# A change to a kernel

A Trainium2 kernel in Tile. Each change is traced through the code before it is run; then its result is given, and at the end why.

## The inputs

From the reference program:

~~~python
kernel_name = 'mk_adaln_d1_jaxref_r4_6d898b'
~~~

The reference program's inputs, by name, type and shape:

~~~text
L0_attn_x: float32 [2, 2048, 256]
L0_attn_qkv_w: float32 [768, 256]
L0_attn_qkv_b: float32 [768]
L0_attn_proj_w: float32 [256, 256]
L0_attn_proj_b: float32 [256]
L0_ffn_gate_w: float32 [8, 256]
L0_ffn_gate_b: float32 [8]
L0_ffn_expert_bias: float32 [8]
L0_ffn_w1: float32 [8, 256, 1024]
L0_ffn_b1: float32 [8, 1024]
L0_ffn_w2: float32 [8, 1024, 256]
L0_ffn_b2: float32 [8, 256]
L0_c: float32 [2, 256]
L0_wmod: float32 [256, 1536]
~~~

## The kernel

This version passes the check below.

~~~python
from contextlib import ExitStack
import numpy as np
import concourse.bass as bass
import concourse.tile as tile
from concourse import mybir
from concourse.bass import ds, ts
from concourse.masks import make_identity
from concourse._compat import with_exitstack
F32 = mybir.dt.float32
F32R = mybir.dt.float32r
I32 = mybir.dt.int32
AF = mybir.ActivationFunctionType
ALU = mybir.AluOpType
AX = mybir.AxisListType
NOSYNC = mybir.DependencyInfo(mybir.DependencyClass.NoSync, mybir.DependencyReason.DATA)
PSUM = bass.MemoryType.PSUM
DRAM = bass.MemoryType.DRAM
P = 128
B, N, C = 2, 2048, 256
H, D = 16, 16
NC2 = C // P
QB = 512
NQB = N // QB
TB = QB // P
NKT = N // P
NG = 4
KD = D + 1
KS = 3 * D
E, FF = 8, 1024
EP = 32
NF = FF // P
NTOK = B * N
NTT = NTOK // P
NEARLY = NTOK - 2 * QB
SOME = -(-(NEARLY // P - 2 * E + 1) // 2)
LEFT = (NTT + E - 1 - 2 * SOME) // 2
PAIRS = LEFT
SINGLES = (NTT + E - 1 - 2 * SOME + E) // 2 - LEFT
W1ROW = NC2 * FF + NF
W2ROW = NF * C + C
NOBODY = 2.0 * NTOK
EPS = 1e-5
SCALE = D**-0.5
SKEW = 5
FASTU = 29
LATE = 2
POOL_W1 = 0
POOL_W2 = 1
UPF = 4
POOL_H = 0
QUIET = 2
QUIET_TO = 13
WAIT = 4
LEAD = 18
@with_exitstack
def adaln_block_kernel(ctx: ExitStack, tc: tile.TileContext, d: dict, out: bass.AP):
    nc = tc.nc
    def dram(shape, name):
        return dpool.tile(shape, F32, tag=name, name=name)
    dpool = ctx.enter_context(tc.tile_pool(name="scratch", bufs=1, space=DRAM))
    kd = [dram([H, 2, D // 2, 2, N], f"kd{b}") for b in range(B)]
    qd = [dram([H, 2, D // 2, 2, N], f"qd{b}") for b in range(B)]
    vd = [dram([NG, P, NKT, 4 * KD], f"vd{b}") for b in range(B)]
    hx = [dram([n, 2 * C], f"hx{n}") for n in (NEARLY, NTOK)]
    perm = dram([E * NTOK + P, 1], "perm")
    const = ctx.enter_context(tc.tile_pool(name="const", bufs=1))
    def ctile(shape, name, dtype=F32, pool=const):
        return pool.tile(shape, dtype, tag=name, name=name)
    cT = ctile([P, NC2, B], "cT")
    nc.sync.dma_start(out=cT, in_=d["cT"])
    ident = ctile([P, P], "ident")
    make_identity(nc, ident)
    mhalf = ctile([P, TB], "mhalf")
    nc.gpsimd.memset(mhalf, -0.5)
    xsrc = d["x"].rearrange("(i t p) c -> i p t c", t=TB, p=P)
    mods = ctile([P, 2, NC2, B], "mods")
    sb_row = [ctile([P, C], f"sb{b}") for b in range(B)]
    cb_row = [ctile([P, C], f"cb{b}") for b in range(B)]
    gapb = [ctile([P, C], f"gapb{b}") for b in range(B)]
    gb0 = ctile([P, C], "gb0")
    gbd = ctile([P, C], "gbd")
    cum = ctile([P, E], "cum")
    nc.gpsimd.memset(cum, 0.0)
    gw = ctile([P, NC2, EP], "gw")
    gbias = ctile([P, 2, E], "gbias")
    ebase = ctile([P, E], "ebase")
    tri = ctile([P, P], "tri")
    ones = ctile([P, P], "ones")
    nc.gpsimd.memset(ones, 1.0)
    tokid = ctile([P, NTT], "tokid")
    rev = ctile([P, E], "rev")
    ap_ = ctx.enter_context(tc.tile_pool(name="attn_w", bufs=1))
    wk1 = ctx.enter_context(tc.tile_pool(name="work1", bufs=1))
    wk2 = ctx.enter_context(tc.tile_pool(name="work2", bufs=2))
    wk3 = ctx.enter_context(tc.tile_pool(name="work3", bufs=3))
    wk4 = ctx.enter_context(tc.tile_pool(name="work4", bufs=4))
    ptp = ctx.enter_context(tc.tile_pool(name="pt", bufs=8))
    ps_s = ctx.enter_context(tc.tile_pool(name="ps_s", bufs=3, space=PSUM))
    ps_m = ctx.enter_context(tc.tile_pool(name="ps_m", bufs=3, space=PSUM))
    ps_av = ctx.enter_context(tc.tile_pool(name="ps_av", bufs=1, space=PSUM))
    ps_w = ctx.enter_context(tc.tile_pool(name="ps_w", bufs=1, space=PSUM))
    prep = ExitStack()
    pr1 = prep.enter_context(tc.tile_pool(name="prep1", bufs=1))
    pr2 = prep.enter_context(tc.tile_pool(name="prep2", bufs=2))
    def atile(shape, name, dtype=F32):
        return ap_.tile(shape, dtype, tag=name, name=name)
    start_turn = [0]
    starting = ["wsmsmsm"]
    def wtile(name, shape=(P, QB)):
        if starting[0]:
            start_turn[0] += 1
            tag = starting[0][start_turn[0] % len(starting[0])]
            pool = {"w": ps_w, "s": ps_s, "m": ps_m}[tag]
        else:
            pool, tag = ps_w, "w"
        return pool.tile(list(shape), F32, tag=tag, name=name)
    av = ps_av.tile([P, QB], F32, tag="av", name="av")
    nc.vector.memset(av, 0.0)
    def ptile(shape, name, dtype=F32):
        return pr1.tile(shape, dtype, tag=name, name=name)
    wqk = [ptile([P, NC2, 4, P], f"wqk{i}", F32R) for i in range(2)]
    bqk = ptile([P, 4], "bqk")
    wv = [ptile([P, NC2, C], f"wv{i}", F32R) for i in range(2)]
    vtmp = ptile([P, NG, TB, 4, KD], "vtmp")
    pwg = [atile([P, NC2, C], f"pwg{b}") for b in range(B)]
    kst = [atile([P, 2, N], f"kst{i}", F32R) for i in range(2)]
    vst = [atile([P, NKT, 4, KD], f"vst{i}") for i in range(2)]
    qst = [atile([P, 2, 2, QB], f"qst{i}", F32R) for i in range(3)]
    nmx = atile([P, P], "nmx")
    for i in range(2):
        nc.vector.memset(qst[i].bitcast(F32), 0.0)
        nc.gpsimd.memset(kst[i].bitcast(F32), 1.0)
    wcol = wk1.tile([P, NC2, 2 * C], F32, tag="T", name="wcol")
    wsrc = d["wmod"].rearrange("(k p) m -> p k m", p=P)
    nc.scalar.dma_start(out=wcol, in_=wsrc[:, :, 0 : 2 * C])
    xin, css, exps, rotated = {}, {}, [], []
    def load_x(i, key, pool=wk3, tag="x"):
        xin[key] = pool.tile([P, TB, C], F32, tag=tag, name="x")
        one = nc.sync.dma_start(out=xin[key], in_=xsrc[i])
        if exps:
            tc.add_manual_dep(one.ins, exps[0].name, NOSYNC, reason="order")
    def load_cs(blk, to=None):
        if to is None:
            to = pr2.tile([P, 2, QB], F32, tag="cs", name="cs")
        css[blk] = to
        nc.sync.dma_start(out=css[blk], in_=d["cs"][:, :, ts(blk, QB)])
    load_x(0, ("x", 0))
    wqk32 = pr2.tile([P, NC2, 4, P], F32, tag="t0", name="wqk32")
    nc.scalar.dma_start(out=wqk32, in_=d["wqk"])
    load_cs(0)
    nc.sync.dma_start(out=bqk, in_=d["bqk"])
    load_x(1, ("x", 1))
    spare = wk1.tile([P, 2 * TB, C], F32, tag="dd", name="spare")
    wv32 = spare[:, 0:NC2]
    load_cs(1, spare[:, TB:].rearrange("p (r a) c -> p r (a c)", r=2))
    load_x(2, ("x", 2))
    load_cs(2)
    nc.sync.dma_start(out=wv32, in_=d["wv"])
    def split(dst, src, eng):
        nc.scalar.copy(dst[0], src)
        eng.tensor_tensor(dst[1], src, dst[0].bitcast(F32), ALU.subtract)
    sc = ctile([P, NC2, B], "sc")
    nc.scalar.activation(sc, cT, AF.Exp, scale=-1.0)
    nc.vector.tensor_scalar_add(sc, sc, 1.0)
    nc.vector.reciprocal(sc, sc)
    nc.vector.tensor_mul(sc, cT, sc)
    pm = wtile("pm", (P, 2, NC2, B))
    for i in range(2):
        for ch in range(NC2):
            for k in range(NC2):
                nc.tensor.matmul(
                    pm[:, i, ch, :], wcol[:, k, ds(i * C + ch * P, P)], sc[:, k, :],
                    start=(k == 0), stop=(k == NC2 - 1),
                )
    nc.vector.tensor_copy(mods[:, 0], pm[:, 0])
    nc.vector.tensor_scalar_add(mods[:, 1], pm[:, 1], 1.0)
    def mod_rows():
        wrow = wk1.tile([P, NC2, 4 * C], F32, tag="dd", name="wrow")
        nc.sync.dma_start(out=wrow, in_=wsrc[:, :, 2 * C :])
        pw = pr2.tile([P, NC2, C], F32, tag="hi", name="pw")
        nc.sync.dma_start(out=pw, in_=d["pw"])
        tmp = pr2.tile([P, 4, C], F32, tag="t0", name="tmp")
        tmp2 = pr2.tile([P, 2, C], F32, tag="t1", name="tmp2")
        pb = tmp[:, 3, :]
        nc.sync.dma_start(out=pb, in_=d["pb"].partition_broadcast(P))
        vbT = ptile([P, NC2], "vbT")
        nc.sync.dma_start(out=vbT, in_=d["vbT"])
        scb = wk1.tile([P, NC2, B, P], F32, tag="T", name="scb")
        nc.gpsimd.tensor_copy(scb, sc.unsqueeze(3).to_broadcast([P, NC2, B, P]))
        vbb = tmp2[:, 0, :].rearrange("p (k n) -> p k n", k=NC2)
        nc.gpsimd.tensor_copy(vbb, vbT.unsqueeze(2).to_broadcast([P, NC2, P]))
        for dst, name in ((gw, "gw"), (tri, "tri"), (tokid, "tokid")):
            nc.sync.dma_start(out=dst, in_=d[name])
        for dst, name in ((ebase, "ebase"), (rev, "rev")):
            nc.sync.dma_start(out=dst, in_=d[name].partition_broadcast(P))
        nc.sync.dma_start(out=gbias[:, 0, :], in_=d["gate_b"].partition_broadcast(P))
        nc.sync.dma_start(out=gbias[:, 1, :], in_=d["expert_bias"].partition_broadcast(P))
        yield
        for b in range(B):
            for kind in range(4):
                pg = wtile("pg", (P, C))
                for k in range(NC2):
                    nc.tensor.matmul(
                        pg, scb[:, k, b, :], wrow[:, k, ts(kind, C)],
                        start=(k == 0), stop=(k == NC2 - 1),
                    )
                if kind in (0, 3):
                    g = tmp[:, 0, :] if kind == 0 else (gb0, gbd)[b]
                    sgn = tmp[:, 1, :]
                    mag = tmp[:, 2, :]
                    nc.scalar.copy(g, pg)
                    nc.vector.tensor_scalar(sgn, g, 0.0, None, ALU.is_ge)
                    nc.gpsimd.tensor_scalar(sgn, sgn, 2.0, -1.0, ALU.mult, ALU.add)
                    nc.vector.scalar_tensor_tensor(mag, g, -1.0, g, ALU.mult, ALU.max)
                    nc.vector.scalar_tensor_tensor(g, mag, 0.25, sgn, ALU.max, ALU.mult)
                    if kind == 0:
                        nc.gpsimd.tensor_tensor(
                            pwg[b], pw, g.unsqueeze(1).to_broadcast([P, NC2, C]), ALU.mult
                        )
                        nc.gpsimd.tensor_tensor(gapb[b], pb, g, ALU.mult)
                        yield
                        pv = wtile("pv", (P, C))
                        for k in range(NC2):
                            nc.tensor.matmul(
                                pv, vbb[:, k, :], pwg[b][:, k, :],
                                start=(k == 0), stop=(k == NC2 - 1),
                            )
                        nc.vector.tensor_tensor(gapb[b], gapb[b], pv, ALU.add)
                elif kind == 1:
                    nc.scalar.copy(sb_row[b], pg)
                else:
                    nc.scalar.activation(cb_row[b], pg, AF.Identity, bias=1.0)
                yield
        nc.gpsimd.tensor_tensor(gbd, gbd, gb0, ALU.subtract)
        nobody = tmp2[:, 1, :]
        nc.gpsimd.memset(nobody, NOBODY)
        nc.sync.dma_start(
            out=perm[0 : E * NTOK, :].rearrange("(p r) o -> p (r o)", p=P), in_=nobody
        )
        nc.sync.dma_start(out=perm[E * NTOK :, :], in_=nobody[:, 0:1])
    scattered = {}
    def scatter(key, **args):
        one = nc.gpsimd.indirect_dma_start(**args).ins
        for other in scattered.setdefault(key, []):
            tc.declare_no_dep(one, other, reason="different rows")
        scattered[key].append(one)
    load_x(3, ("x", 3), wk1, "T")
    split(wqk, wqk32, nc.vector)
    def stats(src):
        st = wk2.tile([P, TB, 6], F32, tag="st", name="st")
        mv = wk2.tile([P, TB, 2], F32, tag="mv", name="mv")
        rstd = wk2.tile([P, TB], F32, tag="rstd", name="rstd")
        shift = wk2.tile([P, TB], F32, tag="shift", name="shift")
        for t in range(TB):
            nc.vector.bn_stats(st[:, t, :], src(t))
            nc.vector.bn_aggr(mv[:, t, :], st[:, t, :])
            yield
        nc.gpsimd.tensor_scalar(rstd, mv[:, :, 1], EPS, None, ALU.add)
        nc.gpsimd.tensor_tensor(rstd, rstd, mhalf, ALU.pow)
        nc.vector.scalar_tensor_tensor(
            shift, mv[:, :, 0], -1.0, rstd, ALU.mult, ALU.mult
        )
        yield
        return shift, rstd
    def hat(eng, dst, src, shift, rstd, t):
        if eng is nc.scalar:
            eng.activation(
                dst, src, AF.Identity, bias=shift[:, t : t + 1], scale=rstd[:, t : t + 1]
            )
        else:
            eng.tensor_scalar(
                dst, src, rstd[:, t : t + 1], shift[:, t : t + 1], ALU.mult, ALU.add
            )
    def layernorm1(b, key, h, engines, lo):
        x = xin.pop(key)
        shift, rstd = yield from stats(lambda t: x[:, t, :])
        for t in range(TB):
            hat(engines[t], x[:, t, :], x[:, t, :], shift, rstd, t)
            if t % 2:
                yield
        yield
        for ch in range(NC2):
            p = wtile("ln_t")
            for t in range(TB):
                nc.tensor.transpose(p[:, ts(t, P)], x[:, t, ts(ch, P)], ident)
            h32 = ptp.tile([P, QB], F32, tag="pt", name="h32")
            nc.scalar.activation(
                h32, p, AF.Identity,
                bias=mods[:, 0, ch, b : b + 1], scale=mods[:, 1, ch, b : b + 1],
            )
            split([part[:, ch, :] for part in h], h32, lo)
            yield
        yield
    PRODUCTS = [(l, m, k) for l, m in ((0, 0), (1, 0), (0, 1)) for k in range(NC2)]
    def rope(h, kind, blk, dst, eng):
        cs = css[blk]
        parts = []
        for eo in range(2):
            p = wtile("qk")
            for n, (l, m, k) in enumerate(PRODUCTS):
                nc.tensor.matmul(
                    p, wqk[l][:, k, 2 * kind + eo, :], h[m][:, k, :],
                    start=(n == 0), stop=(n == len(PRODUCTS) - 1),
                )
            t = pr2.tile([P, 2, QB], F32, tag=f"t{eo}", name="t")
            bias = bqk[:, 2 * kind + eo : 2 * kind + eo + 1]
            if eng is nc.vector:
                for trig in range(2):
                    eng.scalar_tensor_tensor(
                        t[:, trig, :], p, bias, cs[:, trig, :], ALU.add, ALU.mult
                    )
            else:
                nc.scalar.activation(t[:, 0, :], p, AF.Identity, bias=bias)
                for trig in (1, 0):
                    eng.tensor_tensor(t[:, trig, :], t[:, 0, :], cs[:, trig, :], ALU.mult)
            parts.append(t)
            yield
        r, o = parts
        eng.tensor_tensor(r[:, 0, :], r[:, 0, :], o[:, 1, :], ALU.subtract)
        rotated.append(eng.tensor_tensor(r[:, 1, :], r[:, 1, :], o[:, 0, :], ALU.add).ins)
        yield
        hi = pr2.tile([P, 2, QB], F32R, tag="hi", name="hi")
        nc.scalar.copy(hi, r)
        yield
        eng.tensor_tensor(r, r, hi.bitcast(F32), ALU.subtract)
        for l, part in enumerate((hi.bitcast(F32), r)):
            nc.sync.dma_start(out=dst[:, l, :, :, ts(blk, QB)], in_=part)
            yield
    def values(b, h, blk):
        for half in range(2):
            p = wtile("v", (P, 2, C))
            for t in range(2):
                for n, (l, m, k) in enumerate(PRODUCTS):
                    nc.tensor.matmul(
                        p[:, t, :], h[m][:, k, ts(2 * half + t, P)], wv[l][:, k, :],
                        start=(n == 0), stop=(n == len(PRODUCTS) - 1),
                    )
            for t in range(2):
                nc.scalar.copy(
                    vtmp[:, :, 2 * half + t, :, 0:D],
                    p[:, t, :].rearrange("p (g j d) -> p g j d", g=NG, j=4),
                )
            yield
        nc.sync.dma_start(
            out=vd[b][:, :, ts(blk, TB), :].rearrange("g p t c -> p g (t c)"),
            in_=vtmp.rearrange("p g t j d -> p g (t j d)"),
        )
        yield
    def load_k(b, g, cols=slice(0, N)):
        k = kst[(b * NG + g) % 2]
        for j in range(2):
            s = kd[b].rearrange("h l d e n -> h l (d e) n")[4 * g + j : 4 * g + 4 : 2, :, :, cols]
            for i, l in enumerate((0, 0, 1)):
                (nc.scalar if "m" in starting[0] and j else nc.sync).dma_start(
                    out=k[ds(64 * j + D * i, D), :, cols].bitcast(F32),
                    in_=s[:, l].rearrange("p e n -> e p n"),
                )
    def load_v(b, g, tiles=slice(0, NKT)):
        nc.sync.dma_start(
            out=vst[(b * NG + g) % 2].rearrange("p t j d -> p t (j d)")[:, tiles],
            in_=vd[b][g][:, tiles],
        )
    def load_q(u):
        b, g, qb = units[u]
        for j in range(2):
            s = qd[b].rearrange("h l d e n -> h l (d e) n")[
                4 * g + j : 4 * g + 4 : 2, :, :, ts(qb, QB)
            ]
            for i, l in enumerate((0, 1, 0)):
                (nc.scalar if "m" in starting[0] and j else nc.sync).dma_start(
                    out=qst[u % 3][ds(64 * j + D * i, D), j].bitcast(F32),
                    in_=s[:, l].rearrange("p e n -> e p n"),
                )
    units = [(b, g, qb) for b in range(B) for g in range(NG) for qb in range(NQB)]
    NU = len(units)
    mxs = {}
    before = []
    paced = {}
    DVE, ACT = nc.vector.engine, nc.scalar.engine
    def queue(one):
        if before:
            tc.add_manual_dep(one.ins, before[0].name, NOSYNC, reason="order")
        before[:] = [one.ins]
    HEADS = [(0, 0), (0, 1), (1, 0), (1, 1)]
    def max_mm(u, s, c):
        q, k = qst[u % 3], kst[u // NQB % 2]
        kc, qt = s // 4, s % 4
        p, j = HEADS[c]
        pm = ps_m.tile([P, QB], F32, tag="m", name="pm")
        one = nc.tensor.matmul(
            pm, q[0 : P - 1, j, p, ts(qt, P)], k[0 : P - 1, p, ts(kc, QB)],
            start=True, stop=True,
        )
        queue(one)
        paced[DVE] = nc.vector.tensor_reduce(
            mxs[u][:, 2 * j + p, qt, kc : kc + 1], pm, AX.X, ALU.max
        ).ins
    def gather_max(u):
        nc.vector.tensor_reduce(
            nmx[:, 0:16].unsqueeze(2), mxs.pop(u).rearrange("p c t k -> p (c t) k"),
            AX.X, ALU.max, negate=True,
        )
    def set_shift(u):
        p = wtile("mt", (P, P))
        nc.tensor.transpose(p, nmx, ident)
        nt = wk2.tile([16, P], F32R, tag="nt", name="nt")
        nc.vector.tensor_copy(nt, p[0:16, :])
        nc.sync.dma_start(
            out=qst[u % 3][P - 1 : P]
            .bitcast(F32)
            .rearrange("o j p (t n) -> o (j p t) n", n=P),
            in_=nt.bitcast(F32),
        )
    def score(T, c):
        u, i = divmod(T, NKT)
        q, k = qst[u % 3], kst[u // NQB % 2]
        p, j = HEADS[c]
        pool, tag = (ps_m, "m") if c == 3 and T >= NU * NKT - LEAD + LATE else (ps_s, "s")
        s = pool.tile([P, QB], F32, tag=tag, name="s")
        one = nc.tensor.matmul(
            s, k[:, p, ts(i, P)], q[:, j, p, :], start=True, stop=True
        )
        queue(one)
        pt = ptp.tile([P, QB], F32, tag="pt", name="pt")
        one = nc.scalar.activation(pt, s, AF.Exp, scale=SCALE)
        paced[ACT] = one.ins
        if not exps:
            exps.append(one.ins)
        return pt
    def weigh(u, i, pts):
        v = vst[u // NQB % 2]
        for c in (1, 2, 3, 0):
            one = nc.tensor.matmul(
                av[ds(c * 32, KD), :], v[:, i, c, :], pts[c],
                start=(i == 0), stop=(i == NKT - 1),
            )
            queue(one)
    atts = {}
    def normalize(u, ot):
        b, g, qb = units[u]
        if g == 0:
            atts[b, qb] = wk4.tile([P, TB, C], F32, tag="att", name="att")
        yield
        p = wtile("ot_t", (P, TB, P))
        for t in range(TB):
            nc.tensor.transpose(p[:, t, :], ot[:, ts(t, P)], ident)
        pv = p.rearrange("p t (j r) -> p t j r", j=4)
        rec = wk2.tile([P, TB, 4], F32, tag="rec", name="rec")
        nc.vector.reciprocal(rec, pv[:, :, :, D])
        nc.vector.tensor_tensor(
            atts[b, qb][:, :, ts(g, 4 * D)].rearrange("p t (j d) -> p t j d", j=4),
            pv[:, :, :, 0:D],
            rec.unsqueeze(3).to_broadcast([P, TB, 4, D]),
            ALU.mult,
        )
        yield
    def transposed(src, copy):
        T = wk1.tile([P, NC2, QB], F32, tag="T", name="T")
        for ch in range(NC2):
            p = wtile("T_t")
            for t in range(TB):
                nc.tensor.transpose(p[:, ts(t, P)], src(t)[:, ts(ch, P)], ident)
            copy(T[:, ch, :], p)
            yield
        return T
    def finish_block(b, qb, fast):
        i = b * NQB + qb
        small = nc.vector if fast else nc.gpsimd
        load_x(i, ("r", i))
        yield
        xg = xin.pop(("r", i))
        gp = gapb[b].unsqueeze(1).to_broadcast([P, TB, C])
        nc.gpsimd.tensor_tensor(xg, xg, gp, ALU.add)
        att = atts.pop((b, qb))
        aT = yield from transposed(lambda t: att[:, t, :], nc.scalar.copy)
        dd = wk1.tile([P, TB, 2 * C], F32, tag="dd", name="dd")
        for half in range(2):
            p = wtile("po", (P, 2, C))
            for t in range(2):
                for k in range(NC2):
                    nc.tensor.matmul(
                        p[:, t, :], aT[:, k, ts(2 * half + t, P)], pwg[b][:, k, :],
                        start=(k == 0), stop=(k == NC2 - 1),
                    )
            nc.vector.tensor_tensor(
                dd[:, ts(half, 2), C:], p, xg[:, ts(half, 2), :], ALU.add
            )
            yield
        shift, rstd = yield from stats(lambda t: dd[:, t, C:])
        h2 = dd[:, :, 0:C]
        for t in range(TB):
            hat(small, h2[:, t, :], dd[:, t, C:], shift, rstd, t)
            if t % 2:
                yield
        small.tensor_tensor(h2, h2, cb_row[b].unsqueeze(1).to_broadcast([P, TB, C]), ALU.mult)
        yield
        small.tensor_tensor(h2, h2, sb_row[b].unsqueeze(1).to_broadcast([P, TB, C]), ALU.add)
        yield
        yield
        for rows in hx:
            if (i + 1) * QB <= rows.shape[0]:
                nc.sync.dma_start(
                    out=rows[ts(i, QB), :].rearrange("(t p) c -> p t c", p=P), in_=dd
                )
        hT = yield from transposed(lambda t: h2[:, t, :], nc.scalar.copy)
        shape = [P, TB, E]
        p = wtile("gate", (P, P))
        for k in range(NC2):
            for t in range(TB):
                nc.tensor.matmul(
                    p[ds(t * EP, EP), :], gw[:, k, :], hT[:, k, ts(t, P)],
                    start=(k == 0), stop=(k == NC2 - 1),
                )
        gT = wk1.tile([P, P], F32, tag="T", name="gT")
        nc.scalar.copy(gT, p)
        yield
        p = wtile("gate_t", (P, TB, EP))
        nc.tensor.transpose(p.rearrange("p t e -> p (t e)"), gT, ident)
        lg = wk2.tile(shape, F32, tag="lg", name="lg")
        mask = wk2.tile(shape, F32, tag="mask", name="mask")
        best = wk2.tile([P, TB], F32, tag="best", name="best")
        bb = best.unsqueeze(2).to_broadcast(shape)
        for k in range(2):
            nc.vector.tensor_tensor(
                lg, lg if k else p[:, :, 0:E], gbias[:, k, :].unsqueeze(1).to_broadcast(shape), ALU.add
            )
        nc.vector.tensor_reduce(best, lg, AX.X, ALU.max)
        nc.vector.tensor_tensor(lg, lg, bb, ALU.is_equal)
        nc.vector.tensor_tensor(lg, lg, rev.unsqueeze(1).to_broadcast(shape), ALU.mult)
        nc.vector.tensor_reduce(best, lg, AX.X, ALU.max)
        nc.vector.tensor_tensor(mask, lg, bb, ALU.is_equal)
        cm = wk2.tile(shape, F32, tag="cm", name="cm")
        small.tensor_copy(cm[:, 0, :], cum)
        for t in range(TB):
            small.tensor_tensor(
                cm[:, t + 1, :] if t + 1 < TB else cum, cm[:, t, :], mask[:, t, :], ALU.add
            )
        yield
        p = wtile("rank", shape)
        nc.tensor.matmul(
            p.rearrange("p t e -> p (t e)"), tri, mask.rearrange("p t e -> p (t e)"),
            start=True, stop=False,
        )
        nc.tensor.matmul(
            p.rearrange("p t e -> p (t e)"), ones, cm.rearrange("p t e -> p (t e)"),
            start=False, stop=True,
        )
        nc.vector.tensor_tensor(lg, p, ebase.unsqueeze(1).to_broadcast(shape), ALU.add)
        nc.vector.tensor_tensor(lg, lg, mask, ALU.mult)
        nc.vector.tensor_reduce(best, lg, AX.X, ALU.add)
        row = wk2.tile([P, TB], I32, tag="row", name="row")
        nc.vector.tensor_copy(row, best)
        yield
        for t in range(TB):
            scatter(
                "perm", out=perm[:, :],
                out_offset=bass.IndirectOffsetOnAxis(ap=row[:, t : t + 1], axis=0),
                in_=tokid[:, i * TB + t : i * TB + t + 1], in_offset=None,
            )
        yield
    moe = {}
    def open_moe():
        prep.close()
        for name, bufs in (("m1", 1), ("m2", 2), ("m4", 4), ("m7", 7)):
            moe[name] = ctx.enter_context(tc.tile_pool(name=name, bufs=bufs))
        for name, n in (
            ("some", NTT), ("all", NTT), ("odd", NTT // 2), ("slot", NTT), ("enum", 2 * E)
        ):
            moe[name] = mtile([P, n], name)
            nc.sync.dma_start(out=moe[name], in_=d[name].partition_broadcast(P))
        moe["upto"] = mtile([P, 2 * E, 2 * E], "upto")
        nc.sync.dma_start(
            out=moe["upto"].rearrange("p e f -> p (e f)"), in_=d["upto"].partition_broadcast(P)
        )
        moe["part"] = mtile([P, 1], "part")
        nc.sync.dma_start(out=moe["part"], in_=d["part"])
    def mtile(shape, name, dtype=F32):
        return moe["m1"].tile(shape, dtype, tag=name, name=name)
    def tables(pairs, singles, lim, rows):
        ng, ns = pairs + singles, 2 * pairs + singles
        tt, red = nc.vector.tensor_tensor, nc.vector.tensor_reduce
        K = E if lim == "some" else 2 * E
        space = wk1.tile([P, NC2 * QB], F32, tag="T", name="space")
        used = [0]
        def room(shape):
            n = int(np.prod(shape[1:]))
            part = space[:, ds(used[0], n)]
            used[0] += n
            return part if len(shape) == 2 else part.rearrange("p (a b) -> p a b", b=shape[2])
        big = room([P, 2 * E * NTT])
        def summed(shape, vec, by, op, to):
            n = shape[1] * shape[2]
            part = big[:, 0:n].rearrange("p (a b) -> p a b", b=shape[2])
            tt(part, vec, by, op)
            red(to, part, AX.X, ALU.add)
        def over(vec, n):
            return vec.unsqueeze(2).to_broadcast([P, vec.shape[1], n])
        def under(vec, n):
            return vec.unsqueeze(1).to_broadcast([P, n, vec.shape[1]])
        p = wtile("cnt", (P, E))
        nc.tensor.matmul(p, ones, cum, start=True, stop=True)
        cnt, left = room([P, E]), room([P, E])
        nc.vector.tensor_copy(cnt, p)
        summed([P, E, NTT], over(cnt, NTT), under(moe[lim], E), ALU.is_gt, left)
        if "taken" not in moe:
            moe["taken"] = mtile([P, E], "taken")
            nc.vector.memset(moe["taken"], 0.0)
        taken = moe["taken"]
        tt(left, left, taken, ALU.subtract)
        yield
        number, end, base, where = (room([P, K]) for _ in range(4))
        half = number[:, 0:E]
        summed([P, E, NTT // 2], over(left, NTT // 2), under(moe["odd"], E), ALU.is_gt, half)
        nc.vector.tensor_copy(where[:, 0:E], taken)
        if K > E:
            nc.vector.scalar_tensor_tensor(number[:, E:], half, -2.0, left, ALU.mult, ALU.add)
            nc.vector.scalar_tensor_tensor(where[:, E:], half, 2.0, taken, ALU.mult, ALU.add)
        summed([P, K, K], under(number, K), moe["upto"][:, 0:K, 0:K], ALU.mult, end)
        tt(base, end, number, ALU.subtract)
        enum, slot = moe["enum"][:, 0:K], moe["slot"][:, 0:ng]
        nc.vector.scalar_tensor_tensor(where, enum, float(NTT), where, ALU.mult, ALU.add)
        nc.vector.scalar_tensor_tensor(where, base, -2.0, where, ALU.mult, ALU.add)
        yield
        oh = room([P, ng, K])
        ge = big[:, 0 : ng * K].rearrange("p (a b) -> p a b", b=K)
        tt(oh, over(slot, K), under(base, ng), ALU.is_ge)
        tt(ge, over(slot, K), under(end, ng), ALU.is_ge)
        tt(oh, oh, ge, ALU.subtract)
        first, row, te = room([P, ng]), room([P, ns]), room([P, ng])
        summed([P, ng, K], oh, under(where, ng), ALU.mult, first)
        nc.vector.scalar_tensor_tensor(first, slot, 2.0, first, ALU.mult, ALU.add)
        tiles = row[:, 0 : 2 * pairs].rearrange("p (n g) -> p n g", g=2)
        nc.vector.tensor_copy(tiles[:, :, 0], first[:, 0:pairs])
        nc.vector.tensor_scalar(tiles[:, :, 1], first[:, 0:pairs], 1.0, None, ALU.add)
        if singles:
            nc.vector.tensor_copy(row[:, 2 * pairs :], first[:, pairs:])
        tt(row, row, ident[:, 0:ns], ALU.mult)
        rowp = room([P, 1])
        red(rowp, row, AX.X, ALU.add)
        irow = mtile([P, 1], "irow", I32)
        nc.vector.tensor_copy(irow, rowp)
        who = mtile([P, P], "who")
        read = nc.gpsimd.indirect_dma_start(
            out=who, out_offset=None, in_=perm.rearrange("(r p) o -> r (p o)", p=P),
            in_offset=bass.IndirectOffsetOnAxis(ap=irow, axis=0),
        ).ins
        summed([P, ng, K], oh, under(enum, ng), ALU.mult, te)
        iw = mtile([P, ng], f"iw{lim}", I32)
        nc.vector.tensor_scalar(iw, te, float(P), moe["part"], ALU.mult, ALU.add)
        if lim == "some":
            for bound in (end, base):
                nc.vector.tensor_scalar(bound, bound, float(ng), None, ALU.min)
            tt(base, end, base, ALU.subtract)
            nc.vector.scalar_tensor_tensor(taken, base, 2.0, taken, ALU.mult, ALU.add)
        else:
            empty = room([P, ng])
            red(empty, oh, AX.X, ALU.add)
            nc.vector.tensor_scalar(empty, empty, -NOBODY, NOBODY, ALU.mult, ALU.add)
        yield
        p = wtile("who_p", (P, P))
        nc.tensor.transpose(p, who, ident)
        tok = room([P, ns])
        nc.vector.tensor_copy(tok, p[:, 0:ns])
        if lim == "all":
            tiles = tok[:, 0 : 2 * pairs].rearrange("p (n g) -> p n g", g=2)
            tt(tiles, tiles, over(empty[:, 0:pairs], 2), ALU.add)
            tt(tok[:, 2 * pairs :], tok[:, 2 * pairs :], empty[:, pairs:], ALU.add)
        iin = mtile([P, ns], f"iin{lim}", I32)
        nc.vector.tensor_scalar(iin, tok, float(NTOK - 1), None, ALU.min)
        iout = mtile([P, ns], f"iout{lim}", I32)
        nc.vector.tensor_copy(iout, tok)
        in_b1 = mtile([P, ns], f"in_b1{lim}")
        nc.vector.tensor_scalar(in_b1, tok, float(N), None, ALU.is_ge)
        yield
        for i in range(ng):
            cols = range(2 * i, 2 * i + 2) if i < pairs else range(pairs + i, pairs + i + 1)
            groups.append((iw[:, i : i + 1], cols, iin, iout, in_b1, rows, read))
    outd = out.rearrange("b n c -> (b n) c")
    groups = []
    w1s, w2s, xs, xTs, hhs, w1p, w2p = {}, {}, {}, {}, {}, {}, {}
    def fetch(s):
        iw, cols, iin, _, _, rows, read = groups[s]
        xs[s] = []
        for i in cols:
            xs[s].append(moe["m7"].tile([P, 2 * C], F32, tag="xr", name="xr"))
            last = nc.gpsimd.indirect_dma_start(
                out=xs[s][-1], out_offset=None, in_=rows[:, :],
                in_offset=bass.IndirectOffsetOnAxis(ap=iin[:, i : i + 1], axis=0),
            ).ins
        w1s[s] = moe["m2"].tile([P, W1ROW], F32, tag="ew1", name="ew1")
        w2s[s] = moe["m2"].tile([P, W2ROW], F32, tag="ew2", name="ew2")
        for w, src, other in (
            (w1s[s], d["ew1"], read), (w2s[s], d["ew2"], last)
        ):
            with tc.issue_after(last if s else other):
                nc.gpsimd.indirect_dma_start(
                    out=w, out_offset=None, in_=src,
                    in_offset=bass.IndirectOffsetOnAxis(ap=iw, axis=0),
                )
    spare_w2 = [qst[i].rearrange("p j i q -> p (j i q)") for i in (2, 0)]
    def exact(s):
        return UPF if s and len(groups[s][1]) == 2 else 0
    def low(eng, dst, src, high):
        eng.tensor_tensor(dst, src, high.bitcast(F32), ALU.subtract)
    def split_w1(s):
        n = exact(s)
        if not n:
            return
        parts = [
            kst[1][:, i, ds(s % 2 * N // 2, NC2 * n * P)].rearrange("p (k m) -> p k m", k=NC2)
            for i in range(2)
        ]
        w = w1s[s][:, 0 : NC2 * FF].rearrange("p (k m) -> p k m", k=NC2)[:, :, FF - n * P :]
        for k in range(NC2):
            nc.scalar.copy(parts[0][:, k], w[:, k])
            low(nc.gpsimd if k < POOL_W1 else nc.vector, parts[1][:, k], w[:, k], parts[0][:, k])
        w1p[s] = parts
    def split_w2(s):
        w, wh = w2s[s], spare_w2[s % 2]
        wl = []
        for i in range(NF * C // QB):
            part = ts(i, QB)
            nc.scalar.copy(wh[:, part], w[:, part])
            wl.append(ptp.tile([P, QB], F32R, tag="pt", name="wl"))
            low(nc.gpsimd if i < POOL_W2 else nc.vector, wl[i], w[:, part], wh[:, part])
        w2p[s] = wh, wl
    def turn(s):
        g = len(xs[s])
        p = ps_s.tile([P, NC2, g, P], F32, tag="s", name="xT_p")
        for h in range(g):
            for k in range(NC2):
                nc.tensor.transpose(p[:, k, h, :], xs[s][h][:, ts(k, P)], ident)
        p = p.rearrange("p k g n -> p k (g n)")
        n = exact(s)
        parts = [qst[1][:, s % 2, i, :].rearrange("p (k m) -> p k m", k=NC2) for i in range(2)]
        xT = None
        if n < NF:
            xT = moe["m2"].tile([P, NC2, g * P], F32, tag="xT", name="xT")
            nc.vector.tensor_copy(xT, p)
        if n:
            nc.scalar.copy(parts[0], p)
            low(nc.vector, parts[1], xT if n < NF else p, parts[0])
        xTs[s] = xT, parts
    def up(s):
        g, w, (xT, (xh, xl)) = len(xs[s]), w1s.pop(s), xTs.pop(s)
        n = exact(s)
        wh, wl = w1p.pop(s, (None, None))
        hh = kst[0][:, s % 2, 0 : NF * g * P].rearrange("p (f n) -> p f n", f=NF)
        hl = [wk4.tile([P, NF // 2, g * P], F32R, tag="att", name="hlow") for _ in range(2)]
        hhs[s] = hh, hl
        per = QB // (g * P)
        for f0 in range(0, NF, per):
            p = ps_m.tile([P, per, g * P], F32, tag="m", name="ph")
            for i in range(per):
                f = f0 + i
                terms = []
                for k in range(NC2):
                    if f < NF - n:
                        terms.append((w[:, ds(k * FF + f * P, P)], xT[:, k, :]))
                    else:
                        at = ts(f - NF + n, P)
                        for one, two in ((wh, xh), (wh, xl), (wl, xh)):
                            terms.append((one[:, k, at], two[:, k, :]))
                for t, (one, two) in enumerate(terms):
                    nc.tensor.matmul(
                        p[:, i, :], one, two, start=(t == 0), stop=(t == len(terms) - 1)
                    )
            hid = moe["m4"].tile([P, per, g * P], F32, tag="hid", name="hid")
            for i in range(per):
                bias = w[:, NC2 * FF + f0 + i : NC2 * FF + f0 + i + 1]
                nc.scalar.activation(hid[:, i, :], p[:, i, :], AF.Relu, bias=bias)
            high = hh[:, f0 : f0 + per]
            nc.scalar.copy(high, hid)
            low(nc.gpsimd if f0 < POOL_H else nc.vector, hl[f0 // 4][:, f0 % 4 : f0 % 4 + per], hid, high)
    def down(s):
        _, cols, _, iout, in_b1, _, _ = groups[s]
        wh, wl = w2p.pop(s)
        hh, hl = hhs.pop(s)
        w = w2s.pop(s)
        ps = [ps_s.tile([P, C], F32, tag="s", name="py") for _ in cols]
        for f in range(NF):
            w_hi, w_lo = wh[:, ts(f, C)], wl[f // 2][:, ts(f % 2, C)]
            for h, p in enumerate(ps):
                n = ts(h, P)
                hi, lo = hh[:, f, n], hl[f // 4][:, f % 4, n]
                for i, (one, two) in enumerate(((hi, w_hi), (hi, w_lo), (lo, w_hi))):
                    nc.tensor.matmul(
                        p, one, two, start=(f == 0 and i == 0), stop=(f == NF - 1 and i == 2)
                    )
        for p, i, xr in zip(ps, cols, xs.pop(s)):
            gb = moe["m1"].tile([P, C], F32, tag="gb", name="gb")
            nc.vector.scalar_tensor_tensor(
                gb, gbd, in_b1[:, i : i + 1], gb0, ALU.mult, ALU.add
            )
            y = moe["m2"].tile([P, C], F32, tag="yo", name="yo")
            nc.vector.tensor_tensor(y, p, w[:, ds(NF * C, C)], ALU.add)
            nc.vector.tensor_tensor(y, y, gb, ALU.mult)
            nc.vector.tensor_tensor(y, y, xr[:, C:], ALU.add)
            scatter(
                "out", out=outd,
                out_offset=bass.IndirectOffsetOnAxis(ap=iout[:, i : i + 1], axis=0),
                in_=y, in_offset=None, bounds_check=NTOK - 1, oob_is_err=False,
            )
    def experts():
        n = SOME + PAIRS + SINGLES
        fetch(0)
        fetch(1)
        yield
        turn(0)
        yield
        up(0)
        split_w2(0)
        split_w1(1)
        s = 0
        while s < n:
            yield
            if s + 1 < n:
                turn(s + 1)
            while len(groups) < min(s + 3, n):
                yield
            if s + 2 < n:
                fetch(s + 2)
            yield
            if s + 1 < n:
                up(s + 1)
                split_w2(s + 1)
            yield
            down(s)
            if s + 2 < n:
                split_w1(s + 2)
            s += 1
    def run(gen):
        for _ in gen:
            pass
    def skewed(gens, by):
        live, turn = [], 0
        gens = list(gens)
        while gens or live:
            if gens and turn % by == 0:
                live.append(gens.pop(0))
            turn += 1
            live = [g for g in live if next(g, run) is not run]
    h0 = {}
    def split_h(pool=pr2, tags=("hh", "hl")):
        return [pool.tile([P, NC2, QB], F32R, tag=t, name="h") for t in tags]
    def first(blk):
        h0[blk] = split_h() if blk < 2 else split_h(wk4, ("att", "att"))
        yield from layernorm1(0, ("x", blk), h0[blk], (nc.scalar,) * TB, nc.vector if blk < 2 else nc.gpsimd)
        yield from rope(h0[blk], 1, blk, kd[0], nc.vector if blk < 3 else nc.gpsimd)
        load_k(0, 0, slice(blk * QB, (blk + 1) * QB))
        if blk == 0:
            yield from rope(h0[blk], 0, blk, qd[0], nc.vector)
            load_q(blk)
        if blk == 0:
            load_cs(3)
    skewed([first(blk) for blk in range(NQB)], SKEW)
    split(wv, wv32, nc.gpsimd)
    def after_start(one):
        tc.add_manual_dep(one.ins, rotated[-1].name, NOSYNC, reason="order")
    after_start(nc.gpsimd.memset(vtmp[:, :, :, :, D:KD].rearrange("p g t j o -> p (g t) (j o)"), 1.0))
    after_start(nc.gpsimd.memset(nmx, 0.0))
    after_start(nc.gpsimd.memset(qst[2].bitcast(F32), 0.0))
    def rest_of_first():
        yield from rope(h0[1], 0, 1, qd[0], nc.gpsimd)
        load_q(1)
        for blk in range(NQB):
            yield from values(0, h0[blk], blk)
            load_v(0, 0, ts(blk, TB))
        for blk in range(2, NQB):
            yield
            yield from rope(h0[blk], 0, blk, qd[0], nc.gpsimd)
            if blk == 2:
                load_q(blk)
        yield from mod_rows()
    def second(blk):
        i = NQB + blk
        load_x(i, ("x", i))
        load_cs(blk)
        yield
        yield
        h = split_h()
        yield from layernorm1(1, ("x", i), h, (nc.gpsimd,) * TB, nc.gpsimd)
        yield from rope(h, 1, blk, kd[1], nc.gpsimd)
        yield from rope(h, 0, blk, qd[1], nc.gpsimd)
        yield from values(1, h, blk)
    todo = [rest_of_first()] + [second(blk) for blk in range(NQB)]
    run_norm, urgent, later = [], [], []
    def advance(queue, k=1):
        with ExitStack() as behind:
            for ins in paced.values() if queue is todo else ():
                behind.enter_context(tc.issue_after(ins))
            while queue and k:
                if next(queue[0], run) is run:
                    queue.pop(0)
                else:
                    k -= 1
    def first_experts():
        for _ in range(WAIT):
            yield
        yield from tables(SOME, 0, "some", hx[0])
        later.append(experts())
        advance(later)
    starting[0] = "wsss"
    last = None
    for T in range(-LEAD, NU * NKT):
        u, i = divmod(T, NKT)
        if T == 0:
            starting[0] = ""
        mu, ms = divmod(T + LEAD, NKT)
        if mu < NU and ms == 0:
            mxs[mu] = wk2.tile([P, 4, TB, 4], F32, tag="mx", name="mx")
        if T >= 0 and i == 1:
            if 3 <= u + 2 < NU:
                load_q(u + 2)
            if u % NQB == 0 and u + NQB < NU:
                load_k(*units[u + NQB][:2])
        if T >= 0 and i == 2 and u % NQB == 0 and u + NQB < NU:
            load_v(*units[u + NQB][:2])
        if ms == 0 and 0 < mu <= NU:
            set_shift(mu - 1)
        pts = []
        for c in range(4):
            if T >= 0:
                pts.append(score(T, c))
            if mu < NU:
                max_mm(mu, ms, c)
        if mu < NU and ms == NKT - 1:
            gather_max(mu)
        if last is not None:
            weigh(*last)
            lu, li, _ = last
            if li == NKT - 1:
                ot = wk1.tile([P, QB], F32, tag="ot", name="ot")
                nc.scalar.copy(ot, av)
                run_norm.append(normalize(lu, ot))
                b, g, qb = units[lu]
                if g == NG - 1:
                    urgent.append(finish_block(b, qb, u == NU - 1))
                    if (b * NQB + qb + 1) * QB == NEARLY:
                        urgent.append(first_experts())
        last = (u, i, pts) if T >= 0 else None
        if T >= 0:
            advance(run_norm, 2)
            if not 0 <= QUIET_TO - i < QUIET:
                advance(urgent, 1 if u < FASTU else 2)
        advance(todo)
        if not todo and not moe:
            open_moe()
    weigh(*last)
    ot = wk1.tile([P, QB], F32, tag="ot", name="ot")
    nc.scalar.copy(ot, av)
    run(normalize(NU - 1, ot))
    urgent.append(finish_block(B - 1, NQB - 1, True))
    urgent.append(tables(PAIRS, SINGLES, "all", hx[1]))
    while urgent:
        advance(urgent, 2)
        advance(later)
    while later:
        advance(later)
def _rope_tables():
    pos = np.arange(N, dtype=np.float32)
    inv = np.float32(1.0) / np.float32(10000.0) ** (
        np.arange(0, D, 2, dtype=np.float32) / np.float32(D)
    )
    freqs = (pos[None, :] * inv.astype(np.float32)[:, None]).astype(np.float32)
    cs = np.stack([np.cos(freqs), np.sin(freqs)], axis=1)
    return np.tile(cs, (H, 1, 1))
def kernel(**inputs):
    import concourse.bacc as _bacc
    import concourse.tile as _tile
    from concourse.bass_utils import run_bass_kernel_spmd as _run
    a = {k.removeprefix("L0_"): np.asarray(v) for k, v in inputs.items()}
    wqk, bqk = [], []
    for i in range(2):
        w = a["attn_qkv_w"][i * C : (i + 1) * C].reshape(H, D, C)
        bias = a["attn_qkv_b"][i * C : (i + 1) * C].reshape(H, D)
        for eo in range(2):
            wqk.append(w[:, eo::2].reshape(P, C))
            bqk.append(bias[:, eo::2].reshape(P))
    wqk = np.stack(wqk).transpose(2, 0, 1).reshape(NC2, P, 4, P).transpose(1, 0, 2, 3)
    def chunked(w):
        return w.reshape(NC2, P, -1).transpose(1, 0, 2)
    ew1 = np.concatenate(
        [
            a["ffn_w1"].reshape(E, NC2, P, FF).transpose(0, 2, 1, 3).reshape(E, P, NC2 * FF),
            a["ffn_b1"].reshape(E, NF, P).transpose(0, 2, 1),
        ],
        axis=2,
    ).reshape(E * P, W1ROW)
    ew2 = np.concatenate(
        [
            a["ffn_w2"].reshape(E, NF, P, C).transpose(0, 2, 1, 3).reshape(E, P, NF * C),
            np.broadcast_to(a["ffn_b2"][:, None, :], (E, P, C)),
        ],
        axis=2,
    ).reshape(E * P, W2ROW)
    f32 = np.float32
    arrays = {
        "x": a["attn_x"].reshape(NTOK, C),
        "wqk": wqk,
        "bqk": np.stack(bqk, axis=1),
        "wv": chunked(a["attn_qkv_w"][2 * C :].T),
        "vbT": a["attn_qkv_b"][2 * C :].reshape(NC2, P).T,
        "pw": chunked(a["attn_proj_w"].T),
        "pb": a["attn_proj_b"],
        "cs": _rope_tables(),
        "cT": a["c"].T.reshape(NC2, P, B).transpose(1, 0, 2),
        "wmod": a["wmod"],
        "gw": np.pad(chunked(a["ffn_gate_w"].T), ((0, 0), (0, 0), (0, EP - E))),
        "gate_b": a["ffn_gate_b"],
        "expert_bias": a["ffn_expert_bias"],
        "ew1": ew1,
        "ew2": ew2,
        "tri": np.triu(np.ones((P, P), f32), 1),
        "tokid": np.arange(NTOK, dtype=f32).reshape(NTT, P).T,
        "ebase": np.arange(E, dtype=f32) * NTOK,
        "rev": E - np.arange(E, dtype=f32),
        "enum": np.tile(np.arange(E, dtype=f32), 2),
        "slot": np.arange(NTT, dtype=f32),
        "all": np.arange(NTT, dtype=f32) * P,
        "some": np.arange(NTT, dtype=f32) * P + P - 1,
        "odd": np.arange(NTT // 2, dtype=f32) * 2 + 1,
        "upto": np.tril(np.ones((2 * E, 2 * E), f32)).reshape(4 * E * E),
        "part": np.arange(P, dtype=f32).reshape(P, 1),
    }
    nc = _bacc.Bacc("TRN2", target_bir_lowering=False, num_devices=1)
    sent, d = {}, {}
    for name, v in arrays.items():
        sent[f"in_{name}"] = v = np.ascontiguousarray(v)
        d[name] = nc.dram_tensor(
            f"in_{name}", v.shape, mybir.dt.from_np(v.dtype), kind="ExternalInput"
        ).ap()
    out = nc.dram_tensor("out_x", (B, N, C), F32, kind="ExternalOutput").ap()
    with _tile.TileContext(nc, schedule_with_timeline_sim=True) as tc:
        adaln_block_kernel(tc, d, out)
    r = _run(nc, [sent], core_ids=[0])
    return r.results[0]["out_x"]
~~~

## The check

Each version is built for the chip and then run in the instruction-level simulator with its race detector on. The run must end, and the outputs must be finite and agree with the reference within bounds. A version can fail by a data race, a semaphore race, a deadlock, NaN or inf, wrong values, a read of memory that it has not written, or a refusal by the build. The simulator fills memory that was never written with NaN and refuses most reads of bytes that still belong to an earlier tile. Tile gives a tile its slot at its first write; tiles of one tag take their slots in the order in which the code first writes them, while other ready work may be reordered; a deadlock over slots is found when the kernel is built.

## Change 1, to the kernel above

~~~diff
--- before.py
+++ after.py
@@ -31,7 +31,7 @@
 NF = FF // P
 NTOK = B * N
 NTT = NTOK // P
-NEARLY = NTOK - 2 * QB
+NEARLY = NTOK - QB
 SOME = -(-(NEARLY // P - 2 * E + 1) // 2)
 LEFT = (NTT + E - 1 - 2 * SOME) // 2
 PAIRS = LEFT
@@ -47,6 +47,7 @@
 POOL_W1 = 0
 POOL_W2 = 1
 UPF = 4
+LAST_U = 4
 POOL_H = 0
 QUIET = 2
 QUIET_TO = 13
@@ -371,8 +372,18 @@
                     out=qst[u % 3][ds(64 * j + D * i, D), j].bitcast(F32),
                     in_=s[:, l].rearrange("p e n -> e p n"),
                 )
-    units = [(b, g, qb) for b in range(B) for g in range(NG) for qb in range(NQB)]
+    units = []
+    for last in (
+        ((2, 0), (2, 1), (3, 0), (2, 2), (3, 1), (2, 3), (3, 2), (3, 3)),
+        ((2, 0), (2, 1), (3, 0), (3, 1), (2, 2), (3, 2), (2, 3), (3, 3)),
+    ):
+        b = len(units) // (NG * NQB)
+        units += [(b, g, qb) for g in range(NG - 2) for qb in range(NQB)]
+        units += [(b, g, qb) for g, qb in last]
     NU = len(units)
+    whole = [b * NG + g for b, g, _ in units]
+    loads = {NU - whole[::-1].index(G): divmod(G + 2, NG) for G in range(B * NG - 2)}
+    loads[0] = (0, 1)
     mxs = {}
     before = []
     paced = {}
@@ -383,7 +394,7 @@
         before[:] = [one.ins]
     HEADS = [(0, 0), (0, 1), (1, 0), (1, 1)]
     def max_mm(u, s, c):
-        q, k = qst[u % 3], kst[u // NQB % 2]
+        q, k = qst[u % 3], kst[whole[u] % 2]
         kc, qt = s // 4, s % 4
         p, j = HEADS[c]
         pm = ps_m.tile([P, QB], F32, tag="m", name="pm")
@@ -413,7 +424,7 @@
         )
     def score(T, c):
         u, i = divmod(T, NKT)
-        q, k = qst[u % 3], kst[u // NQB % 2]
+        q, k = qst[u % 3], kst[whole[u] % 2]
         p, j = HEADS[c]
         pool, tag = (ps_m, "m") if c == 3 and T >= NU * NKT - LEAD + LATE else (ps_s, "s")
         s = pool.tile([P, QB], F32, tag=tag, name="s")
@@ -428,7 +439,7 @@
             exps.append(one.ins)
         return pt
     def weigh(u, i, pts):
-        v = vst[u // NQB % 2]
+        v = vst[whole[u] % 2]
         for c in (1, 2, 3, 0):
             one = nc.tensor.matmul(
                 av[ds(c * 32, KD), :], v[:, i, c, :], pts[c],
@@ -912,10 +923,10 @@
         if T >= 0 and i == 1:
             if 3 <= u + 2 < NU:
                 load_q(u + 2)
-            if u % NQB == 0 and u + NQB < NU:
-                load_k(*units[u + NQB][:2])
-        if T >= 0 and i == 2 and u % NQB == 0 and u + NQB < NU:
-            load_v(*units[u + NQB][:2])
+            if u in loads:
+                load_k(*loads[u])
+        if T >= 0 and i == 2 and u in loads:
+            load_v(*loads[u])
         if ms == 0 and 0 < mu <= NU:
             set_shift(mu - 1)
         pts = []
@@ -953,7 +964,7 @@
     urgent.append(finish_block(B - 1, NQB - 1, True))
     urgent.append(tables(PAIRS, SINGLES, "all", hx[1]))
     while urgent:
-        advance(urgent, 2)
+        advance(urgent, LAST_U)
         advance(later)
     while later:
         advance(later)
~~~

### Trace

**Step 1. The hunks.**
- `NEARLY = NTOK - QB`: alters `SOME`, `LEFT`, `PAIRS`, the row count of `hx[0]`, and the block after which `first_experts()` is queued.
- `LAST_U = 4`: new constant.
- `units`, `whole`, `loads`: new unit order, and a new schedule for loading `kst` and `vst`.
- `max_mm`, `score`, `weigh`: the buffer index becomes `whole[u] % 2`.
- Main loop: `load_k` and `load_v` fire on `u in loads`.
- Tail: `advance(urgent, LAST_U)`.

**Step 2. Constants.** NEARLY = 3584, which is 28 tiles. SOME = ceil((28−16+1)/2) = 7. LEFT = (32+7−14)//2 = 12. SINGLES = (25+8)//2 − 12 = 4. Before the change these were 5, 14 and 4. In the "all" table ng = 16 and ns = 28, both within `slot`'s 32 columns. The `space` use is 512 + 16 + 64 + 256 + 60 + 1 + 16 + 28 = 953 of 1024, so it fits.

Are 7 full pairs always available? Full tiles number at least 28−7 = 21. Losing at most one odd tile per expert leaves at least 13, and the paired count is even, so it is at least 14 tiles, or 7 pairs. The remainder is at most 39−14 = 25 tiles, so at most 12 pairs and (25+8)//2 = 16 groups. The counts hold.

**Step 3. Unit order.** The comprehension's `last` is the loop variable, and `last = None` resets it later.
- Batch 0: units 0–3 have G=0 and units 4–7 have G=1. Units 8–15 are G2q0, G2q1, G3q0, G2q2, G3q1, G2q3, G3q2, G3q3.
- Batch 1: units 16–19 have G=4 and units 20–23 have G=5. Units 24–31 are G6q0, G6q1, G7q0, G7q1, G6q2, G7q2, G6q3, G7q3.

For every qb, g=0 comes first and g=3 last. So `atts` is created before use and is complete at `g == NG - 1`. The blocks finish in qb order, so `cum` also advances in order.

**Step 4. Key and value loads.** `NU - whole[::-1].index(G)` is the last unit of G plus one. This gives loads = {4:G2, 8:G3, 14:G4, 16:G5, 20:G6, 24:G7, 0:G1}. A load is traced at T = 16u+1. `max_mm` for unit m starts at T = 16m−18.
- G2 is loaded at T=65 and first used at T=110.
- G3 is loaded at T=129 and first used (unit 10) at T=142.
- G4 is loaded at T=225 and first used (unit 16) at T=238.
- G5 is loaded at T=257 and first used at T=302.
- G7 is loaded at T=385 and first used (unit 26) at T=398.

Does a load overwrite a buffer that is still being read? The old group's last score is at T=16u−1 and its last `weigh` is at T=16u. Both come before i=1 (keys) and i=2 (values). At u=14, `kst[0]` takes G4 while units 14 and 15 use `kst[1]`, and the look-ahead maxima of unit 15 use `kst[1]` too. `kd[1]` and `vd[1]` are now read at T=225 instead of T=193, which is later and so after `second` has written them. These accesses are correctly placed.

**Step 5. Tag "att" (4 slots), batch boundary.** `atts[1,0]` is first written in `normalize(16)` at T≈272. `atts[0,0]` is released by `finish_block`, which is queued at T=176. Blocks 1 and 2 are queued at T=208 and T=240. Slots free earlier than before, so no wait forms here.

**Step 6. When the experts start.** The condition `(b*NQB+qb+1)*QB == NEARLY` gives block 6, which is unit 29, queued at T=480 (u=30, i=0). From u ≥ FASTU the advance is 2 per T, skipped at i = 12 and 13.

Yields in `finish_block`: 1 + 2 + 2 + 5 (stats) + 2 + 3 + 2 + 1 + 1 + 1 + 1 = 21. Block 5 (unit 27) is queued at T=448 at one advance per T. It gets 14 advances in u=28 and finishes by T≈467.

Block 6 uses advances 1–21, covering T=480–490. Advance 22 enters `first_experts`, and the four WAIT yields are advances 22–25, falling at T=490, 491, 491 and 494. The four `tables` yields are advances 26–29, falling at T=494, 495, 495 and 496. Advance 30, at T=496, appends the groups and runs `advance(later)`, which traces `fetch(0)` and `fetch(1)` and then yields. Those fetches write only the "xr", "ew1" and "ew2" tiles. The main loop never advances `later` again, so `turn` and `up`, which overwrite `qst[1]` and `kst[0]`, wait for the tail. Unit 31 keeps `qst[1]` and `kst[1]` intact.

`hx[0]` has 3584 rows, written by blocks 0–6 under `(i + 1) * QB <= rows.shape[0]`. All of these writes are traced before the gather. The `perm` read follows block 6's scatters.

**Step 7. Tail interleave with `LAST_U = 4`.** `normalize(31)` runs first, then each round makes four urgent advances and one later advance.
- Round 1: urgent yields 1–4 (load, both `aT` chunks, first projection half), then `turn(0)`.
- Round 2: yields 5–8, then `up(0)`, `split_w2(0)`, `split_w1(1)`.
- Round 3: yields 9–12, then `turn(1)` and `fetch(2)`; 7 groups exist, so there is no stall.
- Round 4: yields 13–16, then `up(1)` and `split_w2(1)`.
- Round 5: yields 17–20, then `down(0)`.
- Round 6: yield 21 and three `tables` yields, then `turn(2)` and `fetch(3)`.
- Round 7: the last `tables` yield, after which the groups are appended.

The table is complete long before group 7 is fetched.

**Step 8. Slot cycles in the tail.**
- Tag "att": the only live tile is `atts[1,3]`, whose last reader is traced in round 1. `up(0)` takes two `hlow` slots and `up(1)` takes two more. `up(2)` follows `down(0)`, so four slots suffice.
- Tag "xr" (7 slots): groups 0–2 hold six. `fetch(3)` is traced after `down(0)`.
- Tag "ew1" (2 slots): `fetch(2)` needs the slot of `w1s[0]`, whose readers are in `up(0)`, traced earlier.
- Tag "ew2" (2 slots): `fetch(2)` needs the slot of `w2s[0]`, whose last reader `w[:, ds(NF * C, C)]` is in `down(0)`, traced later. Does `down(0)` need GpSimd work queued behind that gather? With `POOL_W2 = 1`, GpSimd writes `wl[0]`, but for group 0 that is in round 2, before the gather. `split_w2(1)` on GpSimd feeds only `down(1)`. Block 7 runs with `fast=True`. Its GpSimd statistics instructions feed Vector work traced before `down(0)`, and they sit at yield 10, traced in round 3 before `fetch(2)`. Its scatters come in round 6, after `down(0)`. With four advances per round the statistics precede the gather in trace order, and other ready GpSimd work may be reordered around a gather that waits for its slot, so no cycle forms.
- Tag "pt" (8 slots): two groups hold four each, and `split_w2(2)` follows `down(0)`.
- Tag "T": `space` (table "some"), `aT`, `hT`, `gT` and `space` are written in sequence, and each tile's readers are traced before the next tile's first write.

**Step 9. DRAM ordering.** Block 7's `perm` scatters are declared independent only of other scatters. The earlier `who` read stays tracked. The `out` scatters are declared independent as different rows. That holds because the 7 early groups are full pairs (step 2) and `taken` excludes them from the second table.

**Step 10. Forecast.** No fault was found. The riskiest new access is `load_k` of G4 into `kst[0]` at u=14, in the middle of the interleaved G2/G3 units. It is closed by `NU - whole[::-1].index(G)`, which places it after unit 13's last score, and by `kst[whole[u] % 2]`, which sends units 14 and 15 to the other buffer. The remaining risk is a slot deadlock under the changed tail interleave, where step 8 found no cycle. The version is expected to pass.

Verdict before the run: it passes the check (chance of passing: 82 in 100).

### Result

The version passed the check.

## Why change 1 passed

A near version read memory that it had not written, or went out of bounds:

~~~text
RuntimeError: Attempt to read data for sbuf tensor vst1_146 (id: 37) accessed memory that's uninitialized
~~~

From that version to this one:

~~~diff
--- before.py
+++ after.py
@@ -384,4 +384,5 @@
     whole = [b * NG + g for b, g, _ in units]
     loads = {NU - whole[::-1].index(G): divmod(G + 2, NG) for G in range(B * NG - 2)}
+    loads[0] = (0, 1)
     mxs = {}
     before = []
~~~

The weakest place is the new load schedule. `divmod(G + 2, NG) for G in range(B * NG - 2)` yields only groups 2 to 7, at units 4, 8, 14, 16, 20 and 24. Group 0 is loaded by `first` and `rest_of_first`. Group 1 used to be loaded at u=0 through `units[u + NQB]`, which the change removed. `loads[0] = (0, 1)` restores it: `load_k` at T=1, before unit 4's first `max_mm` at T=46, and `load_v` at T=2, before unit 4's first `weigh` at T=65.

The near version lacks that line. The first write of `vst[1]` is then group 3's `load_v` at T=130, while `v = vst[whole[u] % 2]` selects `vst[1]` for unit 4 at T=65. The message names `vst1_146` but no instruction; `weigh` is the only code that reads `vst`, so its matmul is the reader. `kst[1]` also misses its load and is read earlier, but `nc.gpsimd.memset(kst[i].bitcast(F32), 1.0)` has written it, so nothing is reported there; wrong scores would follow.

The deciding rule comes from the code and the message: each group's keys and values must be loaded before their first read and after the last read by the buffer's previous group. The key `NU - whole[::-1].index(G)` secures the second half. The simulator pass settles nothing about the chip.

The trace in hindsight. The forecast was right. Step 4 decided it by listing the whole schedule, "0:G1" included. It timed five loads but not group 1's, and step 10 named another access as riskiest.

Step 6 is false at "It gets 14 advances in u=28 and finishes by T≈467". Block 4 (unit 26, queued at T=432) is ahead in `urgent` and takes T=448–454. Block 5 gets 7 advances in u=28 and reaches yield 21 at T=470, still before T=480, so the later counts stand.

Step 5's "Slots free earlier than before" holds for blocks 0 and 1 (176, 208 against 208, 224); it also holds for blocks 2 and 3, which are queued at T=240 and T=256 as before but wait less in `urgent` and start at T=240 and T=263 against T=256 and T=279.

The successful build settles step 8's slot-deadlock doubt.

To carry over. When a modular load condition is replaced by a computed table, list every group the consumers read and find its load and first read by trip number, including the first groups that the formula's offset skips. A buffer that was memset beforehand raises no unwritten-memory error when its load is missing.
